# GNN layer kernel: more source tiles gathered early and by one-hot products, their broadcast columns moved into the guard of the hidden-state buffer, and a transpose-mode opening of the block sum

A Trainium2 kernel in raw Bass, reviewed for correctness before it was run.

## The reference

~~~python
import numpy as np
import jax
import jax.numpy as jnp
def _softmax(x, axis=-1):
    return jax.nn.softmax(x, axis=axis)
def _gelu(x):
    return jax.nn.gelu(x, approximate=True)
def _silu(x):
    return jax.nn.silu(x)
def _sigmoid(x):
    return jax.nn.sigmoid(x)
def _layernorm(x, axis=-1, eps=1e-05):
    m = jnp.mean(x, axis=axis, keepdims=True)
    v = jnp.var(x, axis=axis, keepdims=True)
    return (x - m) / jnp.sqrt(v + eps)
def _scatter_add(tgt, idx, src, axis=0):
    return tgt.at[idx].add(src)
def _segment_sum(src, seg, n):
    return jax.ops.segment_sum(src, seg, n)
kernel_name = 'mk_gnn_resnorm_d1_gnn_r8_422397'
def setup_inputs(seed: int=0):
    np.random.seed(seed)
    _w = jnp.asarray
    def _rec_inputs():
        import jax
        import jax.numpy as jnp
        _gk = jax.random.key(seed)
        x = -6.415e-05 + 1 * jax.random.normal(jax.random.fold_in(_gk, 1), (1250, 512), jnp.float32)
        src = jax.random.randint(jax.random.fold_in(_gk, 2), (40000,), 0, 1250, jnp.int32)
        dst = jax.random.randint(jax.random.fold_in(_gk, 3), (40000,), 0, 1250, jnp.int32)
        _o = jnp.argsort(dst, stable=True)
        src = src[_o]
        dst = dst[_o]
        edge_weight1 = -0.00598325 + 0.997157 * jax.random.normal(jax.random.fold_in(_gk, 12), (40000, 1), jnp.float32)
        return (x, src, dst, edge_weight1)
    x, src, dst, edge_weight1 = _rec_inputs()
    def _L0_gnn_setup():
        import jax, jax.numpy as jnp
        import numpy as np
        N, D, E, L = (2500, 512, 20000, 4)
        BN_EPS = 1e-05
        def _gine_layer(x, src, dst, edge_attr, eps, We, be, W1, b1, gamma, beta, W2, b2):
            e = edge_attr @ We + be
            m = jax.nn.relu(x[src] + e)
            agg = jax.ops.segment_sum(m, dst, num_segments=x.shape[0])
            h = ((1.0 + eps) * x + agg) @ W1 + b1
            mu = jnp.mean(h, axis=0)
            var = jnp.mean(jnp.square(h - mu), axis=0)
            h = (h - mu) * jax.lax.rsqrt(var + BN_EPS) * gamma + beta
            h = jax.nn.relu(h)
            return jax.nn.relu(h @ W2 + b2)
        key = jax.random.key(seed)
        ks = jax.random.split(key, 10)
        x = jax.random.normal(ks[0], (N, D), dtype=jnp.float32)
        edge_index = jax.random.randint(ks[1], (2, E), 0, N, dtype=jnp.int64)
        edge_attr = jax.random.normal(ks[2], (E, 1), dtype=jnp.float32)
        s1 = 1.0 / np.sqrt(D)
        params = {'eps': jnp.zeros((L,), jnp.float32), 'We': jax.random.normal(ks[3], (L, 1, D), jnp.float32) * 1.0, 'be': jnp.zeros((L, D), jnp.float32), 'W1': jax.random.normal(ks[4], (L, D, D), jnp.float32) * s1, 'b1': jnp.zeros((L, D), jnp.float32), 'gamma': jnp.ones((L, D), jnp.float32), 'beta': jnp.zeros((L, D), jnp.float32), 'W2': jax.random.normal(ks[5], (L, D, D), jnp.float32) * s1, 'b2': jnp.zeros((L, D), jnp.float32)}
        return {'x': x, 'edge_index': edge_index, 'edge_attr': edge_attr, **params}
    _L0_gnn_all = _L0_gnn_setup()
    _L0_gnn_in = {k: v for k, v in _L0_gnn_all.items() if k in ('eps', 'We', 'be', 'W1', 'b1', 'gamma', 'beta', 'W2', 'b2')}
    del _L0_gnn_all
    return {'x': x, 'src': src, 'dst': dst, 'edge_weight1': edge_weight1, 'L0_gnn_eps': _L0_gnn_in['eps'], 'L0_gnn_We': _L0_gnn_in['We'], 'L0_gnn_be': _L0_gnn_in['be'], 'L0_gnn_W1': _L0_gnn_in['W1'], 'L0_gnn_b1': _L0_gnn_in['b1'], 'L0_gnn_gamma': _L0_gnn_in['gamma'], 'L0_gnn_beta': _L0_gnn_in['beta'], 'L0_gnn_W2': _L0_gnn_in['W2'], 'L0_gnn_b2': _L0_gnn_in['b2']}
def reference(x, src, dst, edge_weight1, L0_gnn_eps, L0_gnn_We, L0_gnn_be, L0_gnn_W1, L0_gnn_b1, L0_gnn_gamma, L0_gnn_beta, L0_gnn_W2, L0_gnn_b2):
    import jax
    import jax.numpy as jnp
    def _L0_gnn_ref(x, edge_index, edge_attr, eps, We, be, W1, b1, gamma, beta, W2, b2):
        import jax, jax.numpy as jnp
        import numpy as np
        N, D, E, L = (2500, 512, 20000, 4)
        BN_EPS = 1e-05
        def _gine_layer(x, src, dst, edge_attr, eps, We, be, W1, b1, gamma, beta, W2, b2):
            e = edge_attr @ We + be
            m = jax.nn.relu(x[src] + e)
            agg = jax.ops.segment_sum(m, dst, num_segments=x.shape[0])
            h = ((1.0 + eps) * x + agg) @ W1 + b1
            mu = jnp.mean(h, axis=0)
            var = jnp.mean(jnp.square(h - mu), axis=0)
            h = (h - mu) * jax.lax.rsqrt(var + BN_EPS) * gamma + beta
            h = jax.nn.relu(h)
            return jax.nn.relu(h @ W2 + b2)
        src, dst = (edge_index[0], edge_index[1])
        for l in range(L):
            x = _gine_layer(x, src, dst, edge_attr, eps[l], We[l], be[l], W1[l], b1[l], gamma[l], beta[l], W2[l], b2[l])
        return x
    edge_index = jnp.stack([src, dst])
    x = _layernorm(x + _L0_gnn_ref(x, edge_index, edge_weight1, L0_gnn_eps, L0_gnn_We, L0_gnn_be, L0_gnn_W1, L0_gnn_b1, L0_gnn_gamma, L0_gnn_beta, L0_gnn_W2, L0_gnn_b2), axis=-1)
    return x
_drawn_inputs = setup_inputs
def setup_inputs(seed=0):
    import zlib
    import numpy as np
    out = dict(_drawn_inputs(seed))
    spreads = {'L0_gnn_eps': (0.0, 2.0),
     'L0_gnn_be': (0.0, 0.1),
     'L0_gnn_b1': (0.0, 2.0),
     'L0_gnn_gamma': (1.0, 0.2),
     'L0_gnn_beta': (0.0, 0.1),
     'L0_gnn_b2': (0.0, 0.1)}
    factors = {}
    for name, (base, spread) in spreads.items():
        noise = np.random.default_rng([zlib.crc32(name.encode()), seed]).standard_normal(out[name].shape)
        drawn = base * np.exp(spread * noise) if base else spread * noise
        out[name] = jnp.asarray(drawn.astype(out[name].dtype))
    for name, factor in factors.items():
        out[name] = (out[name] * factor).astype(out[name].dtype)
    return out
~~~

## The kernel before

This version passed the check below.

Parts that the change does not touch are left out, as marked.

~~~python
import itertools
import numpy as np
import concourse.bass as bass
from concourse import mybir
from contextlib import ExitStack
def gnn_layers(nc, x_pad, src_t, src_late, dst_t, w_t, We, be, W1, W2, b2, vectors, eps, out):
    fp32 = mybir.dt.float32
    bf16 = mybir.dt.bfloat16
    fp32r = mybir.dt.float32r
    i32 = mybir.dt.int32
    ALU = mybir.AluOpType
    ACT = mybir.ActivationFunctionType
    P = 128
    L, D, _ = W1.shape
    C = D // P
    N = out.shape[0]
    BLOCKS = x_pad.shape[0] // P
    T_PAD = src_t.shape[1]
    EDGES = 32 * N
    WIN, RUN, MARGIN = 32, 4, 16
    PAIR = 16
    WINDOWS = PAIR // RUN
    STEP = 2 * PAIR
    HALF = P // 2
    T = -(-EDGES // P)
    LAST = T - (BLOCKS - 1) * STEP
    assert T_PAD == BLOCKS * STEP and STEP * P == P * EDGES // N
    QUADS = STEP // 4
    EPS = 1e-05
    TAIL = N - (BLOCKS - 1) * P + MARGIN
    WARM = 4
    GAP = 3
    GUARD = 2 * P
    PLACED = HALF + 2 * MARGIN
    table = nc.dram_tensor("node_table", (N + 1, D), fp32, kind="Internal").ap()
# ... lines 36 to 41 left out
    RUNS = list(range(0, PAIR, RUN))
    FULL = quads_of(0, RUNS, PAIR, [4] * 4) + quads_of(1, RUNS, PAIR, [4] * 4)
    PARTS = 2
    PRODUCTS = [(part, b) for part in range(PARTS) for b in range(BLOCKS)]
    SHORT = LAST - PAIR
    SHORT_RUNS = [-(-SHORT * g // WINDOWS) for g in range(WINDOWS)]
    FINAL = quads_of(0, RUNS, PAIR, [4] * 4) + quads_of(1, SHORT_RUNS, SHORT, [SHORT - 6, 3, 2, 1])
    W2_SLOT = STEP - 4
    FINAL[7] = [(W2_SLOT - 2 + k, tile, win) for k, (_, tile, win) in enumerate(FINAL[7])]
    assert all(slot < W2_SLOT for quad in FINAL for slot, _, _ in quad)
    assert len({slot for quad in FINAL for slot, _, _ in quad}) == LAST
    STEPS = [FULL] * (BLOCKS - 1) + [FINAL]
    def pe_quads(l, i):
        if i == BLOCKS - 1:
            return (1, 4)
        if l == 0 and i < 4:
            return (3, 7) if i % 2 else (4, 7)
        if i == 0:
            return (4, 7)
        return (1, 3, 5, 7) if i % 2 else (1, 4, 7)
    ON_PE = [[{STEPS[i][q][-1][1] for q in pe_quads(l, i)} for i in range(BLOCKS)] for l in range(L)]
    PE_TILES = [[(i, q) for i in range(BLOCKS) for q in pe_quads(l, i)] for l in range(L)]
    BY_TILE = sorted((STEPS[i][q][-1][1], i % 2, i, q) for i, q in PE_TILES[-1])
    COLUMNS = {(i, q): k for k, (_, _, i, q) in enumerate(BY_TILE)}
    assert all(place in COLUMNS for tiles in PE_TILES for place in tiles)
    ORDER = [BLOCKS - 1] + list(range(BLOCKS - 1))
    ZERO_ROW = N
    EARLY = [(6, [13, 12]), (7, [11, 10, 3]), (8, [0, 1, 2])]
    WRITTEN = [written for written, _ in EARLY] + [BLOCKS]
    SLOT_TILE = {slot: (tile, q) for q, quad in enumerate(FULL) for slot, tile, _ in quad}
    EARLY_TILES = {SLOT_TILE[slot][0] for _, slots in EARLY for slot in slots}
    EARLY_COLUMNS, GROUP_COLUMNS = {}, []
    for _, slots in EARLY:
        first = len(COLUMNS) + len(EARLY_COLUMNS)
        for slot in sorted(slots):
            EARLY_COLUMNS[slot] = len(COLUMNS) + len(EARLY_COLUMNS)
        GROUP_COLUMNS.append((first, first + len(slots)))
    ALL_COLUMNS = len(COLUMNS) + len(EARLY_COLUMNS)
    MISSING = {slot: ORDER[written:] for written, slots in EARLY for slot in slots}
    ADD_ORDER = [3, 0, 1, 2, 10, 11, 12, 13]
    ONEHOT_AT = {3: (1, 0), 0: (1, 3), 1: (1, 5), 2: (1, 7), 10: (0, 0), 11: (0, 3), 12: (0, 6), 13: (1, 0)}
    AGAIN = 7
    EARLY_QUADS = {0: ADD_ORDER[:4], 2: ADD_ORDER[4:6], 3: ADD_ORDER[6:]}
    assert all(SLOT_TILE[slot][1] == q for q, slots in EARLY_QUADS.items() for slot in slots)
    assert not any(set(quads) & set(EARLY_QUADS) for quads in [pe_quads(L - 1, 0)])
    PE_DONE = [sum(len(tiles) for tiles in PE_TILES[:l]) for l in range(L + 1)]
    def shares_of(l):
        shares, done = {}, 0 if l else -1
        for k, (i, q) in enumerate(PE_TILES[l]):
            due = QUADS * i + q - 2
            places = range(done + 1, due + 1)
            cuts = [len(PRODUCTS) * m // len(places) for m in range(len(places) + 1)]
# ... lines 94 to 100 left out
    SHARES = [shares_of(l) for l in range(L)]
    FROM_X = (0, 1, 2, 3, QUADS - 1)
    ELSEWHERE = [[ON_PE[l][i] | (EARLY_TILES if l and i == 0 else set()) for i in range(BLOCKS)] for l in range(L)]
    LANDINGS = [[[16 * sum(tile not in ELSEWHERE[l][i] for _, tile, _ in quad) for quad in STEPS[i]]
# ... lines 105 to 110 left out
    with ctx:
        def sb(name, shape, dt=fp32):
            return ctx.enter_context(nc.sbuf_tensor(name, shape, dt))
        def sem(name):
            return ctx.enter_context(nc.semaphore(name))
        rows = sb("rows", [P, STEP, D])
        onehot = sb("onehot", [P, 2, PAIR, WIN])
        x_now = sb("x_now", [P, BLOCKS, D])
        table_parts = sb("table_parts", [P, PARTS, BLOCKS, D], fp32r)
        src_bc = sb("src_bc", [P, ALL_COLUMNS, P], mybir.dt.float16)
        src_cols = sb("src_cols", [P, ALL_COLUMNS])
        early_rest = sb("early_rest", [P, len(ADD_ORDER)])
        early_src = sb("early_src", [P, len(ADD_ORDER)], i32)
        src_padded = sb("src_padded", [P, STEP], i32)
        src_onehot = sb("src_onehot", [P, 2, BLOCKS, P], fp32r)
        hT = sb("hT", [P, C, GUARD - MARGIN + BLOCKS * P])
        W1_sb = sb("W1_sb", [P, C, D])
        W2_sb = rows[:, W2_SLOT:W2_SLOT + C, :]
        b2_bc = sb("b2_bc", [P, D])
# ... lines 130 to 134 left out
        uT = sb("uT", [P, C, P])
        src_all = sb("src_all", [P, T_PAD], i32)
        def early(c, k, n=T_PAD):
            return hT[:, c, GUARD + k:GUARD + k + n]
        dst_all = early(0, C * P).bitcast(i32)
        w_all = early(1, C * P)
        rest = early(2, C * P)
        starts = early(3, C * P)
        src_rows = hT[0:ALL_COLUMNS, 0, GUARD:GUARD + P]
        w_rest = sb("w_rest", [P, STEP])
        w_parts_cur = sb("w_parts_cur", [P, STEP, 3], bf16)
        def onehot_bf(h):
            late = hT[:, h, GUARD - MARGIN + (BLOCKS - 2) * P:GUARD - MARGIN + BLOCKS * P]
            return late.bitcast(bf16).rearrange("p (t n) -> p t n", n=WIN)
        negw_all = sb("negw_all", [P, T_PAD])
        row_all = sb("row_all", [P, T_PAD])
        local_all = sb("local_all", [P, T_PAD])
        cols = sb("cols", [P, P])
        part = sb("part", [P, 1])
# ... lines 154 to 187 left out
        def pb(name, shape):
            return ctx.enter_context(nc.psum_tensor(name, shape, fp32))
# ... lines 190 to 302 left out
        SLOW_SUMS = 8
# ... lines 304 to 308 left out
        WRITES = 16 * sum(len(real_rows(b)) for b in range(BLOCKS))
        def group_of(k):
            return next(g for g, n in enumerate(WRITTEN) if k < n)
        def written_count(g, times):
            once = 16 * sum(len(real_rows(b)) for k, b in enumerate(ORDER) if group_of(k) == g)
            return times * once + (times - 1) * 16 * len(real_rows(ORDER[-1])) * (g == len(WRITTEN) - 1)
        VECTORS, ADDED = 16 * 2, 16 * 2
        def landed_count(q, l, i):
            return (sum(step[q] for layer in LANDINGS[:l] for step in layer)
                    + sum(step[q] for step in LANDINGS[l][:i + 1]))
        spread_banks = [y_ps[0], y_ps[1], pair_ps[0]]
        SPREADS = -(-ALL_COLUMNS // C)
        HALVES = [slice(0, D // 2), slice(D // 2, D)]
        def y_half(h):
            return y_ps[(BLOCKS - 1 + h) % 3][:, HALVES[h]]
        GROUPS = [slice(0, 1), slice(1, 2), slice(2, C)]
        LAG = 4
        AHEAD = 3
        HR_ORDER = [(m, c) for g in GROUPS for m in range(AHEAD) for c in range(C)[g]]
        HR_ORDER += [(m, c) for m in range(AHEAD, BLOCKS) for c in range(C)]
        def hi_part(k):
            b = ORDER[k]
            nc.scalar.copy(table_parts[:, 0, b, :], table_stage(b)).then_inc(hi_ready, 1)
        def lo_part(engine, ops, k, n, ready):
            b = ORDER[k]
# ... lines 334 to 339 left out
        def _(sp):
            sp.dma_start(src_all[:, :], src_t).then_inc(src_loaded, 16)
            sp.dma_start(dst_all[:, :], dst_t).then_inc(dst_loaded, 16)
            sp.dma_start(w_all[:, :], w_t).then_inc(w_loaded, 16)
            sp.dma_start(be_bc[:, :], be[0:1, :].to_broadcast([P, D])).then_inc(be_loaded, 16)
            sp.dma_start(We_bc[:, :], We[0:1, :].to_broadcast([P, D])).then_inc(We_loaded, 16)
            x_blocks = x_pad.rearrange("(b p) d -> p b d", p=P)
            for k in x_order:
# ... lines 348 to 353 left out
            def load_vectors(l):
                sp.dma_start(eps_cur[:, :], eps[l:l + 1, :].to_broadcast([P, 1])).then_inc(vectors_loaded, 16)
                sp.dma_start(vec[:, :, :], vectors[l:l + 1, :, :, :].rearrange("o p v c -> p (o v) c")).then_inc(vectors_loaded, 16)
            def load_W1(l):
# ... lines 358 to 362 left out
            for l in range(L):
# ... lines 364 to 368 left out
                sp.wait_ge(quad_summed[7], BLOCKS * l + 3)
                sp.dma_start(b2_bc[:, :], b2[l:l + 1, :].to_broadcast([P, D])).then_inc(added_loaded, 16)
                sp.dma_start(be_bc[:, :], be[l + 1:l + 2, :].to_broadcast([P, D])).then_inc(added_loaded, 16)
                sp.wait_ge(quad_summed[7], BLOCKS * (l + 1))
                for c in range(C):
# ... lines 374 to 385 left out
                else:
                    sp.dma_start(We_bc[:, :], We[l + 1:l + 2, :].to_broadcast([P, D])).then_inc(We_loaded, 16)
                    load_vectors(l + 1)
                    load_W1(l + 1)
# ... lines 390 to 401 left out
        def _(pool):
# ... lines 403 to 408 left out
            nc.gpsimd.iota(starts[:, :], [[HALF, 2 * BLOCKS], [0, PAIR]], base=0, channel_multiplier=0,
                           allow_small_or_imprecise_dtypes=True).then_inc(iotas, 1)
            nc.gpsimd.memset(hT[:, :, 0:GUARD], 0.0).then_inc(cleared, 1)
            def gather_quad(q, l, i, source, places):
                for slot, tile, _ in STEPS[i][q]:
# ... lines 414 to 472 left out
        def _(act):
            def keep_consts():
                nc.scalar.copy(cols_ps, cols[:, 0:P])
                nc.scalar.copy(node_ps, node[:, :]).then_inc(consts_ready, 1)
            act.wait_ge(iotas, 1)
            keep_consts()
            act.wait_ge(be_loaded, 16)
            nc.scalar.copy(be_ps, be_bc[:, :])
            act.wait_ge(We_loaded, 16)
            nc.scalar.copy(We_ps[:, :], We_bc[:, :]).then_inc(We_ready, 1)
            act.wait_ge(src_turned, 1)
            nc.scalar.copy(src_rows, y_ps[1][0:ALL_COLUMNS, 0:P]).then_inc(src_rows_ready, 1)
            def keep_spread(m):
                act.wait_ge(src_spread, m + 1)
                k, z = C * m, min(C * m + C, ALL_COLUMNS)
                nc.scalar.copy(src_bc[:, k:z, :].rearrange("q b p -> q (b p)"),
                               spread_banks[m % 3][:, 0:(z - k) * P]).then_inc(src_bc_ready, 1)
            def copy_w(b):
                act.wait_ge(w_summed[0], b + 2)
                act.wait_ge(w_summed[1], b + 2)
                for h in range(2):
                    nc.scalar.mul(pair_w[:, h, :], w_ps[:, 3 * h:3 * h + 3], -1.0).then_inc(w_copied, 1)
            def next_w(b):
                act.wait_ge(w_copied, 2 * b)
                nc.scalar.copy(pair_w[:, 2, :], pair_w[:, 1, :]).then_inc(w_shifted, 1)
                act.wait_ge(w_shifted, b)
                copy_w(b)
            for k in range(BLOCKS):
                if k < SPREADS:
                    keep_spread(k)
                act.wait_ge(staged, k + 1)
                hi_part(k)
            assert SPREADS <= BLOCKS
            for loaded in x_loaded:
                act.wait_ge(loaded, 16)
            def scale_u(n, i):
                act.wait_ge(block_summed, n + 1)
                nc.scalar.activation(u[:, :], x_now[:, i, :], ACT.Identity, scale=eps1[:, 0:1]).then_inc(u_scaled, 1)
            def slow_scale_u(n, i):
                act.wait_ge(block_summed, n + 1)
                nc.scalar.copy(w_sum_cur[:, :], w_sum[:, bass.ds(i, 1)])
                nc.scalar.activation(u[:, :], x_now[:, bass.ds(i, 1), :].rearrange("p o d -> p (o d)"),
                                     ACT.Identity, scale=eps1[:, 0:1]).then_inc(u_scaled, 1)
            def copy_pair(h, n, summed, value):
                act.wait_ge(block_summed, n + 1)
                act.wait_ge(summed, value)
                nc.scalar.copy(pair_sb[:, h, :], pair_ps[h][:, :]).then_inc(pair_copied[h], 1)
            def finish_block(n):
                act.wait_ge(block_summed, n + 2)
                act.wait_ge(h_summed, n + 1)
                nc.scalar.copy(uT[:, :, :], uT_ps[:, :, :]).then_inc(uT_copied, 1)
            def finish_h(n, i):
                act.wait_ge(h_summed, n + 2)
# ... lines 526 to 543 left out
            def edges(l):
                for i in range(BLOCKS):
# ... lines 546 to 553 left out
                    if 0 < i:
                        finish_block(n - 1)
                        nc.scalar.copy(carry[:, :], pair_sb[:, 1, :]).then_inc(carry_copied, 1)
                    scale_u(n, i)
                    copy_pair(0, n, quad_summed[3], n + 2)
# ... lines 559 to 564 left out
            def slow_edges(l):
                act.wait_ge(src_loaded, 16)
                act.wait_ge(negw_ready, 1)
                with act.Fori(0, T) as t:
                    act.wait_ge(slow_done, T * l + t + 1)
                    nc.scalar.copy(src_one[:, :], src_all[:, bass.ds(t, 1)])
                    nc.scalar.copy(row_one[:, :], row_all[:, bass.ds(t, 1)])
                    nc.scalar.copy(negw_one[:, :], negw_all[:, bass.ds(t, 1)]).then_inc(slow_cols, 1)
                with act.Fori(0, BLOCKS) as i:
                    n = BLOCKS * l + i
# ... lines 575 to 577 left out
            def dense(l):
# ... lines 579 to 597 left out
                def prepare_layer():
                    act.wait_ge(We_loaded, 16 * (l + 2))
                    nc.scalar.copy(We_ps[:, :], We_bc[:, :]).then_inc(We_ready, 1)
                relu_places = [0] + list(range(AHEAD, BLOCKS))
                if l == L - 1:
# ... lines 603 to 644 left out
        def _(dve):
# ... lines 646 to 682 left out
            nc.vector.scalar_tensor_tensor(rest[:, :], local_all[:, :], float(WIN - 1), rest[:, :],
                                           ALU.is_gt, ALU.add, accum_out=bad[:, :]).then_inc(bad_counted, 1)
            def make_onehot(to, at, tiles):
                return nc.vector.tensor_tensor(
                    to, cols_ps[:, 0:WIN].unsqueeze(1).to_broadcast([P, tiles, WIN]),
                    local_all[:, at:at + tiles].unsqueeze(2).to_broadcast([P, tiles, WIN]), ALU.is_equal)
            def make_src_onehot(l, k):
                at = COLUMNS[PE_TILES[l][k]]
                nc.vector.tensor_tensor(
                    src_onehot[:, k % 2, :, :], node_ps.unsqueeze(2).to_broadcast([P, BLOCKS, P]),
                    src_bc[:, at:at + 1, :].to_broadcast([P, BLOCKS, P]),
                    ALU.is_equal).then_inc(src_onehot_ready, 1)
            def early_bank(e):
                return [uT_ps[:, :, :].rearrange("p c n -> p (c n)"), h_ps[:, :, :].rearrange("p c n -> p (c n)"),
                        y_ps[0][:, :], y_ps[1][:, :]][e % 4]
            def make_early_onehot(e):
                slot = ADD_ORDER[e]
                (buffer, at), blocks, k = ONEHOT_AT[slot], len(MISSING[slot]), EARLY_COLUMNS[slot]
                nc.vector.tensor_tensor(
                    src_onehot[:, buffer, at:at + blocks, :],
                    node[:, MISSING[slot][0]:MISSING[slot][-1] + 1].unsqueeze(2).to_broadcast([P, blocks, P]),
                    src_bc[:, k:k + 1, :].to_broadcast([P, blocks, P]), ALU.is_equal).then_inc(early_onehot_ready, 1)
            def add_early(l, e):
                slot = ADD_ORDER[e]
                dve.wait_ge(early_landed[slot], 16 * l)
                dve.wait_ge(early_gathered, len(ADD_ORDER) * (l - 1) + e + 1)
                nc.vector.tensor_tensor(rows[:, slot, :], early_bank(e), rows[:, slot, :],
                                        ALU.add).then_inc(early_added, 1)
            def make_early_src():
                first = len(COLUMNS)
                for g, (a, z) in enumerate(GROUP_COLUMNS):
                    low = P * ORDER[WRITTEN[g]] - MARGIN
# ... lines 715 to 723 left out
            def make_place(i):
                nc.vector.tensor_scalar(place0(i, P), cols_ps, target[:, 2 * i:2 * i + 1], None, ALU.is_equal)
                nc.vector.tensor_scalar(place1(i, 0, PLACED), cols_ps[:, 0:PLACED], target[:, 2 * i + 1:2 * i + 2], None,
                                        ALU.is_equal).then_inc(place_ready, 1)
            for _, group in itertools.groupby(BY_TILE, key=lambda place: place[:2]):
                (tile, _, i, q), steps = (places := list(group))[0], len(places)
# ... lines 730 to 735 left out
            nc.vector.tensor_scalar(ident[:, :], cols[:, 0:P], part[:, 0:1], None,
                                    ALU.is_equal).then_inc(src_cols_ready, 1)
            dve.wait_ge(bad_summed, 1)
            then_wait(nc.vector.tensor_scalar(ok[:, :], pair_ps[1][:, 0:1], 0.0, None, ALU.is_equal))
            nc.vector.tensor_scalar(flag[:, :], ok[0:1, 0:1], 0.0, None, ALU.is_equal).then_inc(flag_ready, 1)
            nc.vector.tensor_scalar(mask_lo[:, :], node[:, :], 0.0, None, ALU.is_ge)
            windows = [slice(WIN * g, WIN * (g + 1)) for g in range(WINDOWS)]
# ... lines 743 to 784 left out
            def messages(q, l, i):
                dve.wait_ge(landed[q], landed_count(q, l, i))
                if l == 0 and i == 0 and q in FROM_X:
# ... lines 788 to 790 left out
                    last.then_inc(be_added, 1)
                    dve.wait_ge(be_added, FROM_X.index(q) + 1)
                for slot, tile, _ in STEPS[i][q]:
                    t = STEP * i + tile
# ... lines 795 to 831 left out
            def kept_stats(i):
                for c in range(C):
                    last = nc.vector.bn_stats(stats[:, c, i, :], hT[:, c, P * i:P * (i + 1)])
                return last
            def edge_step(l, i):
                n = BLOCKS * l + i
                for h in range(2):
                    dve.wait_ge(quad_summed[4 * h + 3], n + 1)
                    tiles = SHORT if i == BLOCKS - 1 and h == 1 else PAIR
                    make_onehot(onehot[:, h, 0:tiles, :], STEP * i + h * PAIR, tiles).then_inc(onehot_ready, 1)
                    for q in range(4 * h, 4 * h + 4):
                        if l and i == 0:
                            if q == 0:
                                for e in range(4):
                                    add_early(l, e)
                            if q in EARLY_QUADS:
                                summed = sum(len(slots) for p, slots in EARLY_QUADS.items() if p <= q)
                                dve.wait_ge(early_added, len(ADD_ORDER) * (l - 1) + summed)
                        messages(q, l, i)
                        if l and i == 0 and q == 0:
                            make_early_onehot(AGAIN)
                            add_early(l, 4)
                            add_early(l, 5)
                        if l and i == 0 and q == 1:
                            add_early(l, 6)
                            add_early(l, 7)
                            make_src_onehot(l, 0)
                            make_src_onehot(l, 1)
                        if l == 0 and i == 4 and q == 1:
                            make_early_src()
                        if q in pe_quads(l, i):
                            k = PE_TILES[l].index((i, q)) + 2
                            if k < len(PE_TILES[l]):
                                make_src_onehot(l, k)
                        if q == 0 and l == 0 and i == 0:
                            w_onehots(0)
                            make_place(0)
                        if q == 1 and l == 0 and i == 0:
                            dve.wait_ge(src_bc_ready, SPREADS)
                            make_src_onehot(l, 0)
                        if q == 2 and l == 0 and i == 0:
# ... lines 873 to 886 left out
                        if q == 7 and i == BLOCKS - 1:
                            dve.wait_ge(h_copied, n + 1)
                            kept_stats(i)
                            late_stats(BLOCKS, GUARD + (BLOCKS - 2) * P, GUARD - MARGIN + (BLOCKS - 1) * P)
            dve.wait_ge(cleared, 1)
            dve.wait_ge(flag_ready, 1)
            slow = dve.value_load(flag[0:1, 0:1], min_val=0, max_val=1)
# ... lines 894 to 897 left out
            def edges(l):
# ... lines 899 to 903 left out
                for c in range(C):
# ... lines 905 to 908 left out
                    nc.vector.tensor_scalar(
                        hT[:, c, GUARD - MARGIN + (BLOCKS - 1) * P:GUARD - MARGIN + BLOCKS * P], last_h(c),
                        vec[:, 0, c:c + 1], None, ALU.add).then_inc(h_part_copied if c < C - 1 else h_copied, 1)
                    if c < C - 1:
                        dve.wait_ge(h_part_copied, (C - 1) * l + c + 1)
                    else:
                        dve.wait_ge(h_copied, BLOCKS * l + BLOCKS + 1)
                    nc.vector.bn_stats(stats[:, c, BLOCKS + 1, :],
                                       hT[:, c, GUARD - MARGIN + (BLOCKS - 1) * P:GUARD + N]).then_inc(stats_done, 1)
                    for g, f in enumerate(GROUPS[:-1]):
                        if c == f.stop:
# ... lines 920 to 922 left out
            def slow_edges(l):
                sums = rows[:, SLOW_SUMS:SLOW_SUMS + BLOCKS, :]
                if l == 0:
                    dve.wait_ge(src_bc_ready, SPREADS)
                    make_src_onehot(l, 0)
                dve.wait_ge(lo_ready, BLOCKS * (l + 1))
# ... lines 929 to 936 left out
                with dve.Fori(0, T) as t:
# ... lines 938 to 944 left out
                    for b in range(BLOCKS):
                        m = BLOCKS * (T * l + t) + b
                        dve.wait_ge(slow_chain, k0 + 2 + b)
                        nc.vector.tensor_scalar(onehot_block, cols[:, 0:P], float(P * b), row_one[:, 0:1],
                                                ALU.add, ALU.is_equal).then_inc(slow_onehot, 1)
                        dve.wait_ge(slow_summed, m + 1)
                        nc.vector.tensor_tensor(sums[:, b, :], sums[:, b, :], y_ps[0][:, :],
# ... lines 952 to 969 left out
            def dense(l):
# ... lines 971 to 1005 left out
                else:
                    for k, b in enumerate(ORDER):
                        if k < BLOCKS - 1:
                            add_b2(k, b)
                            nc.vector.scalar_tensor_tensor(table_stage(b), y_stage(b), 0.0, be_bc[:, :],
                                                           ALU.max, ALU.add).then_inc(staged, 1)
                        else:
                            for h, f in enumerate(HALVES):
                                add_b2_half(b, h)
                                nc.vector.scalar_tensor_tensor(
                                    table_stage(b)[:, f], y_stage(b)[:, f], 0.0, be_bc[:, f],
                                    ALU.max, ALU.add).then_inc(staged if h else half_staged, 1)
                        if k:
                            lo_part(dve, nc.vector, k - 1, BLOCKS * (l + 1), lo_ready)
                        if 0 < k <= AGAIN:
                            make_early_onehot(k - 1)
                    lo_part(dve, nc.vector, BLOCKS - 1, BLOCKS * (l + 1), lo_ready)
                    dve.wait_ge(staged, BLOCKS * (l + 2))
                dve.sem_inc(params_free, 1)
            with dve.If(slow == 0):
                for l in range(L):
                    layer_begins(l)
                    edges(l)
                    dense(l)
            with dve.Else():
# ... lines 1031 to 1035 left out
        def _(pe):
            pe.wait_ge(row_ready, 1)
            nc.tensor.matmul(base_ps, ones[0:1, :], row_all[0:1, :], start=True, stop=True).then_inc(base_spread, 1)
            pe.wait_ge(bad_counted, 1)
            nc.tensor.matmul(pair_ps[1][:, 0:1], ones[:, :], bad[:, :], start=True, stop=True).then_inc(bad_summed, 1)
            pe.wait_ge(src_cols_ready, 1)
            nc.tensor.matmul(y_ps[1][0:ALL_COLUMNS, 0:P], src_cols[:, :], ident[:, :],
                             start=True, stop=True).then_inc(src_turned, 1)
            pe.wait_ge(src_rows_ready, 1)
            def spread_src(m):
                if m >= 3:
                    pe.wait_ge(src_bc_ready, m - 2)
                for k in range(C * m, min(C * m + C, ALL_COLUMNS)):
                    last = nc.tensor.matmul(spread_banks[m % 3][:, k % C * P:(k % C + 1) * P],
                                            ident[0:ALL_COLUMNS, k:k + 1].to_broadcast([ALL_COLUMNS, P]), src_rows,
                                            start=True, stop=True)
                last.then_inc(src_spread, 1)
            for m in range(SPREADS):
                spread_src(m)
            def sum_w(b):
                if b:
                    pe.wait_ge(w_sum_ready, b)
                    pe.wait_ge(w_copied, 2 * b)
# ... lines 1059 to 1069 left out
            def place_w(b):
# ... lines 1071 to 1076 left out
                nc.tensor.matmul(w_sum_ps[HALF:P, :], place1(b, 0, HALF), pair_w[:, 1, :],
                                 start=False, stop=True, skip_group_check=True).then_inc(w_placed, 1)
            def sum_quad(q, l, i):
                h, quad = q // 4, STEPS[i][q]
                _, firsts, lasts = tiles_of(STEPS[i], h)
                pe.wait_ge(v_ready[q], BLOCKS * l + i + 1)
                for t in quad:
                    slot, tile, win = t
                    last = nc.tensor.matmul(pair_ps[h][WIN * win:WIN * (win + 1), :],
                                            onehot[:, h, tile - h * PAIR, :], rows[:, slot, :],
                                            start=t in firsts, stop=t in lasts)
                last.then_inc(quad_summed[q], 1)
            def edge_step(l, i):
                n = BLOCKS * l + i
                final = i == BLOCKS - 1
                for q in range(QUADS):
                    if q % 4 == 0:
                        pe.wait_ge(pair_copied[q // 4], n + 1)
                        pe.wait_ge(onehot_ready, 2 * n + q // 4 + 1)
                    sum_quad(q, l, i)
                    if l and i == 0 and q == 0:
                        make_early_rows(l, 6)
                        make_early_rows(l, 7)
                    if 0 < i:
                        if q == 0:
                            open_block(n - 1, l, i - 1, True)
                            add_first_pair(n - 1, i - 1)
                        if q == (1 if final else 2):
                            close_block(n - 1, i - 1)
                        if q == (2 if final else 3):
                            product_h(n - 1, l, i - 1)
                    gather_share(l, QUADS * i + q)
                    if q == 0 and l == 0 and i == 0:
                        sum_w(0)
                    if q == 1 and l == 0:
# ... lines 1112 to 1118 left out
            def gather_share(l, place):
# ... lines 1120 to 1126 left out
                for part, b in products:
                    last = nc.tensor.matmul(y_ps[k % 2][:, :], src_onehot[:, k % 2, b, :], table_parts[:, part, b, :],
                                            start=(part, b) == PRODUCTS[0], stop=(part, b) == PRODUCTS[-1])
                if products[-1] == PRODUCTS[-1]:
                    last.then_inc(tile_gathered, 1)
            def early_bank(e):
                return [uT_ps[:, :, :].rearrange("p c n -> p (c n)"), h_ps[:, :, :].rearrange("p c n -> p (c n)"),
                        y_ps[0][:, :], y_ps[1][:, :]][e % 4]
            def make_early_rows(l, e):
                slot = ADD_ORDER[e]
                buffer, at = ONEHOT_AT[slot]
                pe.wait_ge(early_onehot_ready, len(ADD_ORDER) * (l - 1) + e + 1)
                if e == 2:
                    pe.wait_ge(half_added, l)
                if e == 3:
                    pe.wait_ge(y_added, BLOCKS * l)
                if e >= 4:
                    pe.wait_ge(early_added, len(ADD_ORDER) * (l - 1) + e - 3)
                products = [(m, b, part) for m, b in enumerate(MISSING[slot]) for part in range(PARTS)]
                for m, b, part in products:
                    if e == 0 and part == 0:
                        pe.wait_ge(lo_ready, BLOCKS * l + ORDER.index(b) + 1)
                    last = nc.tensor.matmul(early_bank(e), src_onehot[:, buffer, at + m, :], table_parts[:, part, b, :],
                                            start=(m, part) == (0, 0), stop=(m, b, part) == products[-1])
                last.then_inc(early_gathered, 1)
            def open_block(n, l, i, pairs):
                pe.wait_ge(u_ready, n + 1)
                pe.wait_ge(uT_copied, n + 1)
                chunks = [slice(c * P, (c + 1) * P) for c in range(C)]
                for c, f in enumerate(chunks):
                    last = nc.tensor.matmul(uT_ps[:, c, :], u[:, f], ident[:, :], start=(c == 0),
                                            stop=not pairs, skip_group_check=True)
                if not pairs:
                    last.then_inc(block_summed, 1)
                    return
                pe.wait_ge(place_ready, n + 1)
                if not i:
                    return
                pe.wait_ge(carry_copied, (BLOCKS - 1) * l + i + 1)
                for c, f in enumerate(chunks):
                    nc.tensor.matmul(uT_ps[:, c, 0:PLACED - HALF], carry[:, f], place1(i - 1, HALF, PLACED),
                                     start=False, stop=False, skip_group_check=True)
            def add_first_pair(n, i):
                pe.wait_ge(pair_copied[0], n + 2)
# ... lines 1171 to 1180 left out
            def product_h(n, l, i=None, apart=False):
# ... lines 1182 to 1184 left out
                if i is not None:
                    pe.wait_ge(w_sum_ready, min(i + 2, BLOCKS))
                for c in range(C):
                    for k in range(C):
# ... lines 1189 to 1193 left out
                    elif apart:
                        last.then_inc(h_part_summed, 1)
            def idle_products(to, times):
                for _ in range(times):
                    nc.tensor.matmul(to, src_onehot[:, 0, 0, :], table_parts[:, 0, 0, :], start=True, stop=True)
            pe.wait_ge(flag_ready, 1)
            slow = pe.value_load(flag[0:1, 0:1], min_val=0, max_val=1)
            def edges(l):
                if l == 0:
                    pe.wait_ge(src_bc_ready, SPREADS)
                    gather_share(l, -1)
                else:
                    for e in range(6):
                        make_early_rows(l, e)
                for i in range(BLOCKS):
                    edge_step(l, i)
                idle_products(y_ps[0][:, :], GAP)
                close_block(BLOCKS * l + i, i)
                idle_products(y_ps[0][:, :], GAP)
                product_h(BLOCKS * l + i, l, i, apart=True)
            def slow_edges(l):
                with pe.Fori(0, T) as t:
                    for b in range(BLOCKS):
                        pe.wait_ge(slow_onehot, BLOCKS * (T * l + t) + b + 1)
                        nc.tensor.matmul(y_ps[0][:, :], onehot_block, rows[:, 1, :],
                                         start=True, stop=True).then_inc(slow_summed, 1)
                with pe.Fori(0, BLOCKS) as i:
                    open_block(BLOCKS * l + i, l, i, False)
                    product_h(BLOCKS * l + i, l)
            def dense(l):
# ... lines 1224 to 1239 left out
                for h, f in enumerate(HALVES):
                    pe.wait_ge(y_added, BLOCKS * (l + 1) - 3 + h)
                    for c in range(C):
                        last = nc.tensor.matmul(y_half(h), hT[:, c, at:at + P], W2_sb[:, c, f],
                                                start=(c == 0), stop=(c == C - 1))
                    last.then_inc(y_summed if h else half_summed, 1)
                pe.wait_ge(y_summed, BLOCKS * (l + 1))
                pe.sem_inc(params_free, 1)
# ... lines 1248 to 1255 left out
def kernel(**inputs):
    import concourse.bacc as bacc
    from concourse.bass_utils import run_bass_kernel_spmd
    P, STEP, MARGIN = 128, 32, 16
    x = np.asarray(inputs["x"])
    N, D = x.shape
# ... lines 1262 to 1272 left out
    L = W1.shape[0]
# ... lines 1274 to 1288 left out
    args = [nc.dram_tensor(name, a.shape, mybir.dt.from_np(a.dtype), kind="ExternalInput").ap()
            for name, a in arrays.items()]
    out = nc.dram_tensor("out", (N, D), mybir.dt.float32, kind="ExternalOutput").ap()
# ... lines 1292 to 1295 left out
~~~

## The change

The change moves more row gathering away from the DMA queue. Even blocks from 2 on take four one-hot tiles instead of three after layer 0. A fourth early group (slots 4 to 7) is gathered once nine of the ten table blocks are written, and the tensor engine supplies the missing block.
To fit the extra broadcast source columns, the twelve early columns leave `src_bc` for the first 192 guard columns of each `hT` chunk, viewed as fp16. The one-hot buffers are refilled in a new order (`ONEHOT_ORDER`, `AGAIN`), and the transposes of `u` in `open_block` run in transpose mode to avoid a full fp32 product.

~~~diff
--- before.py
+++ after.py
@@ -54,20 +54,22 @@
     def pe_quads(l, i):
         if i == BLOCKS - 1:
             return (1, 4)
         if l == 0 and i < 4:
-            return (3, 7) if i % 2 else (4, 7)
+            return (3, 7) if i else (4, 7)
         if i == 0:
             return (4, 7)
-        return (1, 3, 5, 7) if i % 2 else (1, 4, 7)
+        if l == 0 and i % 2 == 0:
+            return (1, 5, 7)
+        return (1, 3, 5, 7)
     ON_PE = [[{STEPS[i][q][-1][1] for q in pe_quads(l, i)} for i in range(BLOCKS)] for l in range(L)]
     PE_TILES = [[(i, q) for i in range(BLOCKS) for q in pe_quads(l, i)] for l in range(L)]
     BY_TILE = sorted((STEPS[i][q][-1][1], i % 2, i, q) for i, q in PE_TILES[-1])
     COLUMNS = {(i, q): k for k, (_, _, i, q) in enumerate(BY_TILE)}
     assert all(place in COLUMNS for tiles in PE_TILES for place in tiles)
     ORDER = [BLOCKS - 1] + list(range(BLOCKS - 1))
     ZERO_ROW = N
-    EARLY = [(6, [13, 12]), (7, [11, 10, 3]), (8, [0, 1, 2])]
+    EARLY = [(6, [13, 12]), (7, [11, 10, 3]), (8, [0, 1, 2]), (9, [4, 5, 6, 7])]
     WRITTEN = [written for written, _ in EARLY] + [BLOCKS]
     SLOT_TILE = {slot: (tile, q) for q, quad in enumerate(FULL) for slot, tile, _ in quad}
     EARLY_TILES = {SLOT_TILE[slot][0] for _, slots in EARLY for slot in slots}
     EARLY_COLUMNS, GROUP_COLUMNS = {}, []
@@ -77,12 +79,14 @@
             EARLY_COLUMNS[slot] = len(COLUMNS) + len(EARLY_COLUMNS)
         GROUP_COLUMNS.append((first, first + len(slots)))
     ALL_COLUMNS = len(COLUMNS) + len(EARLY_COLUMNS)
     MISSING = {slot: ORDER[written:] for written, slots in EARLY for slot in slots}
-    ADD_ORDER = [3, 0, 1, 2, 10, 11, 12, 13]
-    ONEHOT_AT = {3: (1, 0), 0: (1, 3), 1: (1, 5), 2: (1, 7), 10: (0, 0), 11: (0, 3), 12: (0, 6), 13: (1, 0)}
-    AGAIN = 7
-    EARLY_QUADS = {0: ADD_ORDER[:4], 2: ADD_ORDER[4:6], 3: ADD_ORDER[6:]}
+    ADD_ORDER = [3, 0, 1, 2, 4, 5, 6, 7, 10, 11, 12, 13]
+    ONEHOT_AT = {3: (1, 0), 0: (1, 3), 1: (1, 5), 2: (1, 7), 4: (1, 9), 10: (0, 0), 11: (0, 3), 12: (0, 6),
+                 5: (1, 0), 6: (1, 1), 7: (1, 2), 13: (1, 3)}
+    AGAIN = [5, 6, 7, 13]
+    ONEHOT_ORDER = [slot for slot in ADD_ORDER if slot not in AGAIN] + AGAIN
+    EARLY_QUADS = {0: ADD_ORDER[:4], 1: ADD_ORDER[4:8], 2: ADD_ORDER[8:10], 3: ADD_ORDER[10:]}
     assert all(SLOT_TILE[slot][1] == q for q, slots in EARLY_QUADS.items() for slot in slots)
     assert not any(set(quads) & set(EARLY_QUADS) for quads in [pe_quads(L - 1, 0)])
     PE_DONE = [sum(len(tiles) for tiles in PE_TILES[:l]) for l in range(L + 1)]
     def shares_of(l):
@@ -116,9 +120,9 @@
         rows = sb("rows", [P, STEP, D])
         onehot = sb("onehot", [P, 2, PAIR, WIN])
         x_now = sb("x_now", [P, BLOCKS, D])
         table_parts = sb("table_parts", [P, PARTS, BLOCKS, D], fp32r)
-        src_bc = sb("src_bc", [P, ALL_COLUMNS, P], mybir.dt.float16)
+        src_bc = sb("src_bc", [P, len(COLUMNS), P], mybir.dt.float16)
         src_cols = sb("src_cols", [P, ALL_COLUMNS])
         early_rest = sb("early_rest", [P, len(ADD_ORDER)])
         early_src = sb("early_src", [P, len(ADD_ORDER)], i32)
         src_padded = sb("src_padded", [P, STEP], i32)
@@ -140,8 +144,15 @@
         w_all = early(1, C * P)
         rest = early(2, C * P)
         starts = early(3, C * P)
         src_rows = hT[0:ALL_COLUMNS, 0, GUARD:GUARD + P]
+        EACH = len(EARLY_COLUMNS) // C
+        def early_bc(a, z):
+            assert a // EACH == (z - 1) // EACH
+            guard = hT[:, a // EACH, 0:EACH * P // 2].bitcast(mybir.dt.float16)
+            return guard.rearrange("q (b p) -> q b p", p=P)[:, a % EACH:a % EACH + z - a, :]
+        def src_column(k):
+            return src_bc[:, k:k + 1, :] if k < len(COLUMNS) else early_bc(k - len(COLUMNS), k - len(COLUMNS) + 1)
         w_rest = sb("w_rest", [P, STEP])
         w_parts_cur = sb("w_parts_cur", [P, STEP, 3], bf16)
         def onehot_bf(h):
             late = hT[:, h, GUARD - MARGIN + (BLOCKS - 2) * P:GUARD - MARGIN + BLOCKS * P]
@@ -316,9 +327,11 @@
         def landed_count(q, l, i):
             return (sum(step[q] for layer in LANDINGS[:l] for step in layer)
                     + sum(step[q] for step in LANDINGS[l][:i + 1]))
         spread_banks = [y_ps[0], y_ps[1], pair_ps[0]]
-        SPREADS = -(-ALL_COLUMNS // C)
+        SPREAD = [(k, min(k + C, len(COLUMNS))) for k in range(0, len(COLUMNS), C)]
+        SPREAD += [(k, k + EACH) for k in range(len(COLUMNS), ALL_COLUMNS, EACH)]
+        SPREADS = len(SPREAD)
         HALVES = [slice(0, D // 2), slice(D // 2, D)]
         def y_half(h):
             return y_ps[(BLOCKS - 1 + h) % 3][:, HALVES[h]]
         GROUPS = [slice(0, 1), slice(1, 2), slice(2, C)]
@@ -483,10 +496,11 @@
             act.wait_ge(src_turned, 1)
             nc.scalar.copy(src_rows, y_ps[1][0:ALL_COLUMNS, 0:P]).then_inc(src_rows_ready, 1)
             def keep_spread(m):
                 act.wait_ge(src_spread, m + 1)
-                k, z = C * m, min(C * m + C, ALL_COLUMNS)
-                nc.scalar.copy(src_bc[:, k:z, :].rearrange("q b p -> q (b p)"),
+                k, z = SPREAD[m]
+                to = src_bc[:, k:z, :] if k < len(COLUMNS) else early_bc(k - len(COLUMNS), z - len(COLUMNS))
+                nc.scalar.copy(to.rearrange("q b p -> q (b p)"),
                                spread_banks[m % 3][:, 0:(z - k) * P]).then_inc(src_bc_ready, 1)
             def copy_w(b):
                 act.wait_ge(w_summed[0], b + 2)
                 act.wait_ge(w_summed[1], b + 2)
@@ -501,9 +515,11 @@
                 if k < SPREADS:
                     keep_spread(k)
                 act.wait_ge(staged, k + 1)
                 hi_part(k)
-            assert SPREADS <= BLOCKS
+            act.wait_ge(cleared, 1)
+            for k in range(BLOCKS, SPREADS):
+                keep_spread(k)
             for loaded in x_loaded:
                 act.wait_ge(loaded, 16)
             def scale_u(n, i):
                 act.wait_ge(block_summed, n + 1)
@@ -689,20 +705,19 @@
             def make_src_onehot(l, k):
                 at = COLUMNS[PE_TILES[l][k]]
                 nc.vector.tensor_tensor(
                     src_onehot[:, k % 2, :, :], node_ps.unsqueeze(2).to_broadcast([P, BLOCKS, P]),
-                    src_bc[:, at:at + 1, :].to_broadcast([P, BLOCKS, P]),
+                    src_column(at).to_broadcast([P, BLOCKS, P]),
                     ALU.is_equal).then_inc(src_onehot_ready, 1)
             def early_bank(e):
                 return [uT_ps[:, :, :].rearrange("p c n -> p (c n)"), h_ps[:, :, :].rearrange("p c n -> p (c n)"),
                         y_ps[0][:, :], y_ps[1][:, :]][e % 4]
-            def make_early_onehot(e):
-                slot = ADD_ORDER[e]
+            def make_early_onehot(slot):
                 (buffer, at), blocks, k = ONEHOT_AT[slot], len(MISSING[slot]), EARLY_COLUMNS[slot]
                 nc.vector.tensor_tensor(
                     src_onehot[:, buffer, at:at + blocks, :],
                     node[:, MISSING[slot][0]:MISSING[slot][-1] + 1].unsqueeze(2).to_broadcast([P, blocks, P]),
-                    src_bc[:, k:k + 1, :].to_broadcast([P, blocks, P]), ALU.is_equal).then_inc(early_onehot_ready, 1)
+                    src_column(k).to_broadcast([P, blocks, P]), ALU.is_equal).then_inc(early_onehot_ready, 1)
             def add_early(l, e):
                 slot = ADD_ORDER[e]
                 dve.wait_ge(early_landed[slot], 16 * l)
                 dve.wait_ge(early_gathered, len(ADD_ORDER) * (l - 1) + e + 1)
@@ -841,21 +856,25 @@
                     make_onehot(onehot[:, h, 0:tiles, :], STEP * i + h * PAIR, tiles).then_inc(onehot_ready, 1)
                     for q in range(4 * h, 4 * h + 4):
                         if l and i == 0:
                             if q == 0:
-                                for e in range(4):
-                                    add_early(l, e)
+                                add_early(l, 0)
+                                for slot in AGAIN[:3]:
+                                    make_early_onehot(slot)
+                                add_early(l, 1)
+                                add_early(l, 2)
+                                make_early_onehot(AGAIN[3])
+                                add_early(l, 3)
                             if q in EARLY_QUADS:
                                 summed = sum(len(slots) for p, slots in EARLY_QUADS.items() if p <= q)
                                 dve.wait_ge(early_added, len(ADD_ORDER) * (l - 1) + summed)
                         messages(q, l, i)
                         if l and i == 0 and q == 0:
-                            make_early_onehot(AGAIN)
-                            add_early(l, 4)
-                            add_early(l, 5)
+                            for e in range(4, 8):
+                                add_early(l, e)
                         if l and i == 0 and q == 1:
-                            add_early(l, 6)
-                            add_early(l, 7)
+                            for e in range(8, 12):
+                                add_early(l, e)
                             make_src_onehot(l, 0)
                             make_src_onehot(l, 1)
                         if l == 0 and i == 4 and q == 1:
                             make_early_src()
@@ -1016,10 +1035,10 @@
                                     table_stage(b)[:, f], y_stage(b)[:, f], 0.0, be_bc[:, f],
                                     ALU.max, ALU.add).then_inc(staged if h else half_staged, 1)
                         if k:
                             lo_part(dve, nc.vector, k - 1, BLOCKS * (l + 1), lo_ready)
-                        if 0 < k <= AGAIN:
-                            make_early_onehot(k - 1)
+                        if 0 < k <= len(ADD_ORDER) - len(AGAIN):
+                            make_early_onehot(ONEHOT_ORDER[k - 1])
                     lo_part(dve, nc.vector, BLOCKS - 1, BLOCKS * (l + 1), lo_ready)
                     dve.wait_ge(staged, BLOCKS * (l + 2))
                 dve.sem_inc(params_free, 1)
             with dve.If(slow == 0):
@@ -1044,10 +1063,11 @@
             pe.wait_ge(src_rows_ready, 1)
             def spread_src(m):
                 if m >= 3:
                     pe.wait_ge(src_bc_ready, m - 2)
-                for k in range(C * m, min(C * m + C, ALL_COLUMNS)):
-                    last = nc.tensor.matmul(spread_banks[m % 3][:, k % C * P:(k % C + 1) * P],
+                for k in range(*SPREAD[m]):
+                    at = (k - SPREAD[m][0]) * P
+                    last = nc.tensor.matmul(spread_banks[m % 3][:, at:at + P],
                                             ident[0:ALL_COLUMNS, k:k + 1].to_broadcast([ALL_COLUMNS, P]), src_rows,
                                             start=True, stop=True)
                 last.then_inc(src_spread, 1)
             for m in range(SPREADS):
@@ -1093,11 +1113,11 @@
                     if q % 4 == 0:
                         pe.wait_ge(pair_copied[q // 4], n + 1)
                         pe.wait_ge(onehot_ready, 2 * n + q // 4 + 1)
                     sum_quad(q, l, i)
-                    if l and i == 0 and q == 0:
-                        make_early_rows(l, 6)
-                        make_early_rows(l, 7)
+                    if l and i == 0 and q < 2:
+                        make_early_rows(l, 8 + 2 * q)
+                        make_early_rows(l, 9 + 2 * q)
                     if 0 < i:
                         if q == 0:
                             open_block(n - 1, l, i - 1, True)
                             add_first_pair(n - 1, i - 1)
@@ -1134,9 +1154,9 @@
                         y_ps[0][:, :], y_ps[1][:, :]][e % 4]
             def make_early_rows(l, e):
                 slot = ADD_ORDER[e]
                 buffer, at = ONEHOT_AT[slot]
-                pe.wait_ge(early_onehot_ready, len(ADD_ORDER) * (l - 1) + e + 1)
+                pe.wait_ge(early_onehot_ready, len(ADD_ORDER) * (l - 1) + ONEHOT_ORDER.index(slot) + 1)
                 if e == 2:
                     pe.wait_ge(half_added, l)
                 if e == 3:
                     pe.wait_ge(y_added, BLOCKS * l)
@@ -1154,9 +1174,9 @@
                 pe.wait_ge(uT_copied, n + 1)
                 chunks = [slice(c * P, (c + 1) * P) for c in range(C)]
                 for c, f in enumerate(chunks):
                     last = nc.tensor.matmul(uT_ps[:, c, :], u[:, f], ident[:, :], start=(c == 0),
-                                            stop=not pairs, skip_group_check=True)
+                                            stop=not pairs, is_transpose=True, skip_group_check=True)
                 if not pairs:
                     last.then_inc(block_summed, 1)
                     return
                 pe.wait_ge(place_ready, n + 1)
@@ -1202,9 +1222,9 @@
                 if l == 0:
                     pe.wait_ge(src_bc_ready, SPREADS)
                     gather_share(l, -1)
                 else:
-                    for e in range(6):
+                    for e in range(8):
                         make_early_rows(l, e)
                 for i in range(BLOCKS):
                     edge_step(l, i)
                 idle_products(y_ps[0][:, :], GAP)
~~~

## The check

The check is the build for the chip, then a run in the instruction-level simulator with its race detector on. The run must end, and the outputs must be finite and agree with the reference within bounds. The ways it can end:

A. it passes
B. a data race: two accesses to the same memory (SBUF, PSUM or DRAM) that nothing orders, a PSUM bank conflict among them
C. a semaphore race: a wait that different increments can meet, or an increment or clear that is not ordered with a wait and can change what the wait sees
D. deadlock or hang: instructions wait on each other for ever, whether the build finds the cycle, the simulator stops, or the run times out
E. NaN or inf turns up in an output or on the way
F. wrong values: finite, but they differ from the reference by more than the check allows
G. a read of memory that was never written or still holds another tile's data, or an access out of bounds
H. the build refuses the kernel: no space, an operand or instruction that the hardware rules do not allow, or a check of the builder such as low-precision accumulation
I. the chip stops the program with an error

## The review, before the run

**Sizes.** BLOCKS = 10 and C = 4. `PE_TILES[-1]` holds 2 + 8·4 + 2 = 36 tiles, so `len(COLUMNS)` = 36. There are 12 early columns, so `ALL_COLUMNS` = 48 and `EACH` = 3. `SPREAD` has nine entries for `src_bc` (m = 0..8) and four for the guard (m = 9..12), so `SPREADS` = 13. `src_bc` shrinks from 40 to 36 columns, which outweighs the wider small tensors.

**Guard writes against the memset (least trusted).** Pool runs `nc.gpsimd.memset(hT[:, :, 0:GUARD], 0.0).then_inc(cleared, 1)`. ACT now writes the same bytes in `keep_spread` for every m >= 9. The new `act.wait_ge(cleared, 1)` stands after the `for k in range(BLOCKS)` loop and before `for k in range(BLOCKS, SPREADS)`, so it covers m = 10, 11 and 12 only.

Trip k = 9 of the first loop calls `keep_spread(9)`. `SPREAD[9]` = (36, 39), so the target is `early_bc(0, 3)`, that is `hT[:, 0, 0:192]`. This write comes before the wait.

Other orderings could still cover it. Before that copy ACT has waited for `iotas` >= 1, `be_loaded`, `We_loaded`, `src_turned`, `src_spread` >= 10 and `staged` >= 9. The shown iotas precede the memset. The source-column chain runs through DVE and PE, and DVE's own `dve.wait_ge(cleared, 1)` comes much later, just before the flag load. Only `staged` could help, if Pool does the first staging after its memset. That code is not shown. If DVE stages, nothing orders Pool's write before ACT's, however far apart they run in time.

**Other guard readers.** `kept_stats(i)` reads columns `P * i`, so i = 0 or 1 would see fp16 pairs as huge fp32 values and could overflow. The useful statistics are i = 2..9 plus two late ones. The calls for small i are not shown.

**Reads of the guard.** DVE waits `src_bc_ready` >= SPREADS before its first source one-hot. Safe.

**Spread banks.** PE waits `src_bc_ready` >= m - 2 before reusing a bank, and `edges(0)` waits for all 13. ACT can reach m = 12 without needing a later PE step. Safe.

**Early one-hots.** Eight are made in `dense` (k = 1..8) and four in `edge_step`, which makes 12 per layer. This matches `len(ADD_ORDER) * (l - 1) + ONEHOT_ORDER.index(slot) + 1`.
- Slots 5, 6 and 7 overwrite (1, 0..2), last read for slot 3. `add_early(l, 0)` waits for that product first.
- Slot 13 overwrites (1, 3..6), last read for slots 0 and 1. `add_early(l, 1)` and `add_early(l, 2)` come first.
- Initial use of buffer 0 is 3 + 3 + 4 blocks and of buffer 1 is 3 + 2 + 2 + 2 + 1, both exactly ten.

**Early products and adds.** PE makes e = 0..7 before the block, 8 and 9 after quad 0, and 10 and 11 after quad 1. Each e >= 4 waits `early_added` for e - 4, so its bank is free. The DVE thresholds 4, 8, 10 and 12 are reached in program order, with no cycle. `make_src_onehot(l, 0)` follows adds 8..11, so `y_ps` and both one-hot buffers are free when tile gathering restarts.

**Columns and groups.** Every layer's tiles lie in `COLUMNS`. The even groups for quads 1, 3 and 5 are blocks 2, 4, 6, 8, quad 7 has 0, 2, 4, 6, 8, and quad 4 has only 0. All are regular steps. The fourth group misses only block 8.

**Transpose mode.** The operand order still gives `u.T`. The PSUM page of the Trainium skill says an fp32 transpose, unlike a narrow one, set the written bits, so the later `start=False` products should accumulate. The simulator's treatment is a small risk.

**Early DMA into slots 4..7.** The last block's sums must precede the new table blocks, so those sums no longer read these rows. The Pool code for it is not shown.

Chances: A 0.32, B 0.48, C 0.01, D 0.03, E 0.05, F 0.06, G 0.01, H 0.03, I 0.01.
Forecast: B.

## The result

The version failed with a data race.

~~~text
RaceCondition: Single-core race (core 0)
WRITE(hT) without proper synchronization with prior op WRITE(hT) which is Pool instruction #10, but this WRITE is only synchronized with Pool instructions through #9.
Prior Instruction I-264 :  PL Memset out=[dt.float32@hT_set:[[6080, 128], [1520, 4], [1, 256]]] mode=Const constant=0  update:S[cleared]++1
Current Instruction I-4162 : ACT TensorCopy wait:S[src_spread]>=10 out=[dt.float16@hT_set:[[12160, 128], [1, 384]]] in=[dt.float32@y_ps0_set:[[512, 128], [1, 384]]]  update:S[src_bc_ready]++1
~~~

## The repair

A later version passed the same check. Against the failing version:

~~~diff
--- before.py
+++ after.py
@@ -505,24 +505,23 @@
                 act.wait_ge(w_summed[0], b + 2)
                 act.wait_ge(w_summed[1], b + 2)
                 for h in range(2):
                     nc.scalar.mul(pair_w[:, h, :], w_ps[:, 3 * h:3 * h + 3], -1.0).then_inc(w_copied, 1)
             def next_w(b):
                 act.wait_ge(w_copied, 2 * b)
                 nc.scalar.copy(pair_w[:, 2, :], pair_w[:, 1, :]).then_inc(w_shifted, 1)
                 act.wait_ge(w_shifted, b)
                 copy_w(b)
+            act.wait_ge(cleared, 1)
             for k in range(BLOCKS):
-                if k < SPREADS:
-                    keep_spread(k)
+                keep_spread(k)
                 act.wait_ge(staged, k + 1)
                 hi_part(k)
-            act.wait_ge(cleared, 1)
             for k in range(BLOCKS, SPREADS):
                 keep_spread(k)
             for loaded in x_loaded:
                 act.wait_ge(loaded, 16)
             def scale_u(n, i):
                 act.wait_ge(block_summed, n + 1)
                 nc.scalar.activation(u[:, :], x_now[:, i, :], ACT.Identity, scale=eps1[:, 0:1]).then_inc(u_scaled, 1)
             def slow_scale_u(n, i):
                 act.wait_ge(block_summed, n + 1)
~~~

## Why

**The fault.** The change puts the twelve early source columns into the first 192 words of each `hT` chunk. Pool zeroes those words at the start with `nc.gpsimd.memset(hT[:, :, 0:GUARD], 0.0).then_inc(cleared, 1)`. ACT needs a wait on `cleared` before its first write there, and the wait comes one trip too late.

**The count.** `COLUMNS` has 36 entries and C is 4, so `SPREAD` holds nine entries for `src_bc` (m = 0 to 8). Four guard entries follow (m = 9 to 12). The message confirms BLOCKS = 10: the chunk length 1520 equals 256 - 16 + 10·128. The loop `for k in range(BLOCKS)` therefore runs `keep_spread(0)` to `keep_spread(9)`. Only after it does ACT reach `act.wait_ge(cleared, 1)`, which covers m = 10, 11 and 12.

**The message.** The current instruction waits `src_spread` >= 10, which is `src_spread, m + 1` with m = 9. It reads `y_ps0`, which is `spread_banks[9 % 3]`. It writes 384 fp16 elements from the start of `hT`, which is `early_bc(0, 3)`: 192 fp32 words of chunk 0. The memset covers 256 words of each of the four chunks, so the two writes overlap in those 192 words.

The message says the write is synchronised with Pool only through #9, while the memset is #10. By then ACT has waited for `iotas`, `be_loaded`, `We_loaded`, `src_turned`, ten spreads and `staged` >= 9. None of these waits, directly or through another engine, orders the memset. DVE's own wait on `cleared` stands just before its flag load and gives ACT nothing here.

The previous version had 32 + 8 = 40 columns, hence ten spreads, all into `src_bc`. ACT then wrote nothing into the guard through this path.

**The repair.** Moving `act.wait_ge(cleared, 1)` above the first loop puts it before every `keep_spread`, m = 9 included. This cures the fault: the increment is attached to the memset itself, so the zeroing has completed before any column is copied. It does not merely quiet the detector. The passing run shows that the earlier wait closes no cycle.

The wait is wider than needed, because m = 0 to 8 write only `src_bc`. Waiting just before `keep_spread(9)` should also do; not run.

Dropping `if k < SPREADS` has no effect, since SPREADS is 13 and k stays below 10. The repair leaves the new early group, `ONEHOT_ORDER`, the smaller `src_bc` and `is_transpose=True` as they were. The passing run clears them within this check.

**Not settled.** The iota into `starts` just before the memset, whose increment of `iotas` ACT waits for, is the natural candidate for #9 itself. It is not shown whether the two writes came close in simulated time: the message reports missing order, not wrong data.

## On a chip

It could do harm: the Trainium skill's architecture overview says the engines run in parallel and that unsynchronised access to the same memory is a real hazard. A memset landing after the copy would zero the source numbers of columns 36 to 38 and so spoil their one-hot products. By the code the memset stands near the start of Pool's program and the copy follows ten spreads and nine staged blocks, so losing that race looks unlikely, but no chip run is shown.

## The review in hindsight

The review was right and named the exact instruction. The deciding step was to build `SPREAD` with numbers and place each trip against the wait: "`SPREAD[9]` = (36, 39), so the target is `early_bc(0, 3)`, that is `hT[:, 0, 0:192]`. This write comes before the wait." It then listed every wait ACT had already met and asked whether any passed through the memset.

It left one door open, "Only `staged` could help", because the staging code is left out. The message shuts that door: after `staged` >= 9, ACT was still ordered with Pool only through #9. The 0.32 for a pass reflects that open point and is fair.

The repair's passing run also answers its other doubts. The guard keeps its fp16 contents, the `u` transposes keep transpose mode, and slots 4 to 7 are still gathered early.

## What to carry to other kernels

When a buffer is moved into memory that another engine initialises, find the first loop trip that writes the new place and check that the wait on the initialising instruction stands before that trip. Work it out with the real sizes: a wait put between two loops does not protect the first, and here the guard entries began at m = 9 while the split was at 10. Being late in the program is not an order; some chain of semaphores must lead from the completion of the initialising instruction to the access.
